# A change to a kernel

A Trainium2 kernel in Tile for eight cores. Each change is traced through the code before it is run; then its result is given, and at the end why.

## The inputs

From the reference program:

~~~python
kernel_name = 'mk_decoder_postln_d1_seqx_r4_000eb5'
~~~

The reference program's inputs, by name, type and shape, before any split over the cores:

~~~text
x: bfloat16 [1, 2048, 256]
ctx_1024: bfloat16 [1, 1601, 256]
L0_attn_Wq: bfloat16 [256, 512]
L0_attn_Wk: bfloat16 [256, 512]
L0_attn_Wv: bfloat16 [256, 512]
L0_attn_Wo: bfloat16 [512, 256]
L0_attn_bo: bfloat16 [256]
L0_xattn_Wq: bfloat16 [256, 256]
L0_xattn_bq: bfloat16 [256]
L0_xattn_Wk: bfloat16 [256, 256]
L0_xattn_bk: bfloat16 [256]
L0_xattn_Wv: bfloat16 [256, 256]
L0_xattn_bv: bfloat16 [256]
L0_xattn_Wo: bfloat16 [256, 256]
L0_xattn_bo: bfloat16 [256]
L0_ffn_gate_w: bfloat16 [16, 256]
L0_ffn_w1: bfloat16 [16, 128, 256]
L0_ffn_w3: bfloat16 [16, 128, 256]
L0_ffn_w2: bfloat16 [16, 256, 128]
L0_ffn_sw1: bfloat16 [128, 256]
L0_ffn_sw3: bfloat16 [128, 256]
L0_ffn_sw2: bfloat16 [256, 128]
~~~

## The kernel

This version passes the check below. Parts that the changes do not touch are left out, as marked.

~~~python
from concourse import bass, mybir
from concourse.masks import make_identity
BF = mybir.dt.bfloat16
F16 = mybir.dt.float16
F32 = mybir.dt.float32
I32 = mybir.dt.int32
ALU = mybir.AluOpType
ACT = mybir.ActivationFunctionType
AX = mybir.AxisListType
ENG = mybir.EngineType
GROUPS = [list(range(8))]
P = 128
NH = 16
HD = 16
NK = 1601
NCH = 13
EPS = 1e-5
SAFE_LO = 1e-25
SAFE_HI = 1e25
def input_shard_spec():
    c = ("core_a", "core_b", "hbm")
    return {
        "x": (None, c, None),
        "L0_ffn_w1": (c, None, None),
        "L0_ffn_w3": (c, None, None),
        "L0_ffn_w2": (c, None, None),
        "L0_attn_Wo": (("core_a", "core_b"), "hbm"),
    }
def kernel(tc, ins, outs):
    nc = tc.nc
    out = outs[0]
    with (
        tc.sbuf_pool(name="cst", bufs=1) as cst,
        tc.sbuf_pool(name="wk", bufs=2) as wk,
        tc.sbuf_pool(name="w1", bufs=1) as w1,
        tc.sbuf_pool(name="pp", bufs=3) as pp,
        tc.psum_pool(name="ps_s", bufs=1) as ps_s,
# ... lines 38 to 40 left out
    ):
        BANK = 2048
        turn = [0]
        def bank(name, b, w=512):
            return ps_s.tile([P, w], F32, name=name, offset=b * BANK)
        def big(name):
            turn[0] ^= 2
            return bank(name, turn[0], 1024)
        def misc(name, shape=(P, 512), dt=F32):
            return ps_m.tile(list(shape), dt, name=name, tag="m")
        def sb(name, shape, dt):
            return cst.tile(list(shape), dt, name=name)
# ... lines 53 to 72 left out
        def wload(eng, dst, key):
            eng.dma_start(out=dst[:], in_=ins[key].rearrange("(a p) f -> p a f", p=P))
# ... lines 75 to 87 left out
        wload(nc.sync, wxo, "L0_xattn_Wo")
        ident = sb("ident", [P, P], BF)
        make_identity(nc, ident[:])
        for i, k in enumerate(("L0_xattn_bq", "L0_xattn_bk", "L0_xattn_bv")):
            nc.gpsimd.dma_start(out=bias[:, i, :], in_=ins[k].rearrange("(a p) -> p a", p=P))
        nc.gpsimd.dma_start(out=bob[:], in_=ins["L0_attn_bo"].rearrange("(o f) -> o f", o=1).to_broadcast([P, 256]))
        nc.gpsimd.dma_start(out=bxo[:], in_=ins["L0_xattn_bo"].rearrange("(o f) -> o f", o=1))
        mask = sb("mask", [P, 8, 64], F16)
        nc.gpsimd.memset(mask[:], 1.0)
        nc.gpsimd.affine_select(out=mask[:], in_=mask[:], compare_op=ALU.is_ge, fill=0.0, base=0,
                                pattern=[[-16, 8], [0, 64]], channel_multiplier=1)
        nc.gpsimd.affine_select(out=mask[:], in_=mask[:], compare_op=ALU.is_ge, fill=0.0, base=15,
                                pattern=[[16, 8], [0, 64]], channel_multiplier=-1)
        wos32 = sb("wos32", [P, P], F32)
        nc.gpsimd.tensor_copy(wos32[:], wos)
        biasf = sb("biasf", [P, 3, 2], F32)
        nc.gpsimd.tensor_copy(biasf[:], bias[:])
        mhalf = sb("mhalf", [P, 2], F32)
        nc.gpsimd.memset(mhalf[:], -0.5)
        KVW = 2 * 192 + 2 * NH * 17
        kvm = sb("kvm", [P, KVW], F16)
        ktm = kvm[:, 0:384].rearrange("p (h f) -> p h f", h=2)
        vm = kvm[:, 384:KVW].rearrange("p (u h e) -> p u h e", u=2, h=NH)
        vL = sb("vL", [P, NH, 17], F16)
        nc.gpsimd.memset(vm[:, :, :, 16:17], 1.0)
        nc.gpsimd.memset(vL[:, :, 16:17], 1.0)
        for src, dst in ((ins["L0_ffn_w1"], w1n), (ins["L0_ffn_w3"], w3n)):
            nc.sync.dma_start(out=dst[:, 0:2, :], in_=src.rearrange("e h c -> h e c"))
        for e in range(2):
            nc.sync.dma_start(out=w2n[:, e, :, :], in_=ins["L0_ffn_w2"][e].rearrange("(a p) h -> p a h", p=P))
        nc.sync.dma_start(out=w1n[:, 2, :], in_=ins["L0_ffn_sw1"][:, :])
        nc.sync.dma_start(out=w3n[:, 2, :], in_=ins["L0_ffn_sw3"][:, :])
        nc.sync.dma_start(out=w2n[:, 2, :, :], in_=ins["L0_ffn_sw2"].rearrange("(a p) h -> p a h", p=P))
        nc.gpsimd.dma_start(out=gwn[:], in_=ins["L0_ffn_gate_w"][:, :])
        warm = sb("warm", [P, 512], BF)
        nc.vector.memset(warm[:], 0.0)
        ones = sb("ones", [P, P], BF)
        nc.vector.memset(ones[:], 1.0)
        onesf = sb("onesf", [P, 1], F32)
        nc.vector.memset(onesf[:], 1.0)
        ident16 = sb("ident16", [P, P], F16)
        nc.vector.tensor_copy(ident16[:], ident[:])
        identf = sb("identf", [P, P], F32)
        def layernorm_tail(st, rs):
            mv = wk.tile([P, 2], F32, name="mv", tag="mv")
            y = wk.tile([P, 1], F32, name="y", tag="y")
            hv = wk.tile([P, 1], F32, name="hv", tag="hv")
            nc.vector.bn_aggr(mv[rs, :], st[rs, :])
            nc.vector.tensor_scalar(hv[rs, :], mv[rs, 1:2], EPS, None, ALU.add)
            nc.gpsimd.tensor_tensor(y[rs, :], hv[rs, :], mhalf[rs, 0:1], ALU.pow)
            return mv, y
        def layernorm_parts(src, rs):
            st = wk.tile([P, 6], F32, name="st", tag="st")
            nc.vector.bn_stats(st[rs, :], src)
            return layernorm_tail(st, rs)
        man = tc.manual_schedule(engines={ENG.PE, ENG.Activation, ENG.DVE, ENG.SP, ENG.Pool})
        man.__enter__()
        pw = big("pwarm")
        for _ in range(6):
            nc.tensor.matmul(pw[:, 0:512], warm[:, 0:P], warm[:], start=True, stop=True)
        xT = sb("xT", [P, 2, 256], BF)
        pt = misc("pxT", (P, 2, 256), BF)
        for t in range(2):
            for a in range(2):
                nc.tensor.transpose(pt[:, a, t * P:(t + 1) * P], xs[:, t, a * P:(a + 1) * P], ident[:])
        nc.vector.tensor_copy(xT[:, :, 0:P], pt[:, :, 0:P])
        nc.vector.tensor_copy(xT[:, :, P:256], pt[:, :, P:256])
        ek = sb("ek", [P, 2, 512], BF)
        vv = sb("vv", [P, 2, 512], F16)
        pk = big("pk")
        pv = big("pv")
        for dst, w in ((pk, wak), (pv, wav)):
            for t in range(2):
                for a in range(2):
                    nc.tensor.matmul(dst[:, t * 512:(t + 1) * 512], xT[:, a, t * P:(t + 1) * P], w[:, a, :], start=a == 0, stop=a == 1)
        for t in range(2):
            nc.scalar.activation(ek[:, t, :], pk[:, t * 512:(t + 1) * 512], ACT.Exp)
        for t in range(2):
            nc.vector.tensor_copy(vv[:, t, :], pv[:, t * 512:(t + 1) * 512])
        cT = sb("cT", [P, 2, 256], BF)
        cTL = sb("cTL", [P, 2, 65], BF)
        KTL = sb("KTL", [P, 2, 65], F16)
        ptc = misc("ptc", (P, 2, 256), BF)
        for a in range(2):
            for u in range(2):
                nc.tensor.transpose(ptc[:, a, u * P:(u + 1) * P], cAB[:, u, a * P:(a + 1) * P], ident[:])
        nc.scalar.copy(cT[:], ptc[:])
        pcs = [ps_o.tile([P, 260], F32, name="pcA", tag="o"), ps_y.tile([P, 260], F32, name="pcB", tag="y")]
        cx = sb("cx", [P, 4, 2, 65], F32)
        for j in range(4):
            pc = pcs[j // 2]
            for t in range(2):
                nc.tensor.matmul(pc[:, 256 + j % 2:257 + j % 2], ek[:, t, j * P:(j + 1) * P], ones[:, 0:1], start=t == 0, stop=t == 1)
            for t in range(2):
                nc.tensor.matmul(pc[:, (j % 2) * P:(j % 2) * P + P], vv[:, t, j * P:(j + 1) * P], ek[:, t, j * P:(j + 1) * P], start=t == 0, stop=t == 1)
        for g, eng in enumerate((nc.vector.tensor_copy, nc.scalar.copy)):
            pc = pcs[g]
            eng(cx[:, 2 * g:2 * g + 2, :, 64:65], pc[:, 256:258].unsqueeze(2).unsqueeze(3).to_broadcast([P, 2, 2, 1]))
# ... lines 186 to 198 left out
        for hf in range(2):
            nc.vector.tensor_scalar(ktm[:, hf, :], pk2[:, hf, 0:192], biasf[:, 1, hf:hf + 1], None, ALU.add)
        pv2 = misc("pv2", (P, 2, 256))
        for u in range(2):
# ... lines 203 to 205 left out
        KVg = cst.tile([P, 8, KVW], F16, name="KVg", tag="KVg")
        KTg = KVg[:, :, 0:384].rearrange("p r (h f) -> p r h f", h=2)
        vg = KVg[:, :, 384:KVW].rearrange("p r (u h e) -> p r u h e", u=2, h=NH)
        eq = cst.tile([P, 2, 512], F32, name="eq", tag="eq")
        qn = sb("qn", [P, 2, 512], F16)
        qT = sb("qT", [P, 4, 256], F16)
        NDEN = 49
# ... lines 213 to 221 left out
        def eqv(t):
            return eq[:, t, :].rearrange("p (h d) -> p h d", h=8)
        def qsum(t):
            nc.vector.tensor_reduce(sq[:, t, :], eqv(t), AX.X, ALU.add)
            nc.vector.reciprocal(rq[:, t, :], sq[:, t, :])
        def qmul(t):
            nc.vector.tensor_tensor(qn[:, t, :].rearrange("p (h d) -> p h d", h=8), eqv(t),
                                    rq[:, t, :].unsqueeze(2).to_broadcast([P, 8, 64]), ALU.mult)
        def qtrans(t):
            pt = misc("pqT", (P, 4, P), F16)
            for j in range(4):
                nc.tensor.transpose(pt[:, j, :], qn[:, t, j * P:(j + 1) * P], ident16[:])
            nc.scalar.copy(qT[:, :, t * P:(t + 1) * P], pt[:])
        wmine = sb("wmine", [P, 2, 768], BF)
        wsh = sb("wsh", [P, 768], BF)
        def wtrans(e, eng):
            dst = wmine[:, e, :] if e < 2 else wsh[:, :]
            pt = misc("pw", (P, 768), BF)
            for a in range(2):
                nc.tensor.transpose(pt[:, a * P:(a + 1) * P], w1n[:, e, a * P:(a + 1) * P], ident[:])
                nc.tensor.transpose(pt[:, 256 + a * P:256 + (a + 1) * P], w3n[:, e, a * P:(a + 1) * P], ident[:])
                nc.tensor.transpose(pt[:, 512 + a * P:512 + (a + 1) * P], w2n[:, e, a, :], ident[:])
            if eng == 0:
                nc.vector.tensor_copy(dst[:, 0:512], pt[:, 0:512])
                nc.vector.tensor_scalar(dst[:, 512:768], pt[:, 512:768], 0.5, None, ALU.mult)
            else:
                nc.scalar.copy(dst[:, 0:512], pt[:, 0:512])
                nc.scalar.activation(dst[:, 512:768], pt[:, 512:768], ACT.Copy, scale=0.5)
        wtrans(0, 1)
        cs = sb("cs", [P, 65], F32)
        rs = sb("rs", [P, 1], F32)
        g16 = sb("g16", [P, P], F16)
        qsum(0)
        nc.vector.tensor_reduce(cs[:], ca[:].rearrange("p r f -> p f r"), AX.X, ALU.add)
        nc.vector.reciprocal(rs[:], cs[:, 64:65])
        qmul(0)
        pG = misc("pG")
        for h in range(2):
            hs = slice(h * 64, h * 64 + 64)
            nc.tensor.matmul(pG[hs, 0:P], cs[hs, 0:64], wos32[hs, :], start=True, stop=True)
        nc.vector.tensor_scalar(g16[:], pG[:, 0:P], rs[:], 0.125, ALU.mult, ALU.mult)
        Gall = sb("Gall", [P, 8, P], F16)
# ... lines 264 to 267 left out
        with tc.collective(replica_groups=GROUPS, shared_outs=[KVg[:]], sems=1) as cc:
            (recv,) = cc.sems
            cc.remote_dma_broadcast_einops(KVg[:], kvm[:], remote_sem=recv, repeat="R p f -> S p R f")
            cc.wait_inc(recv, 16, acquire=[KVg[:]])
        nc.gpsimd.tensor_copy(den[:, 48:49], cs[:, 64:65])
        bvb = sb("bvb", [P, 2], BF)
        crow = sb("crow", [1, 256], BF)
# ... lines 275 to 278 left out
        KB = sb("KB", [P, 2, 4, P], F16)
        vB = sb("vB", [P, 4, NH, 17], F16)
        def warmup(tile, c, w=512):
            for _ in range(c):
                nc.tensor.matmul(tile[:, 0:w], warm[:, 0:P], warm[:, 0:w], start=True, stop=True)
        pwd = big("pwarm2")
        ptl = misc("ptl", (P, 2, P), BF)
        for a in range(2):
            nc.tensor.transpose(ptl[:, a, 0:65], cL[0:65, a * P:(a + 1) * P], ident[0:65, 0:65])
        nc.scalar.copy(cTL[:], ptl[:, :, 0:65])
        qtrans(0)
        wtrans(1, 1)
# ... lines 291 to 293 left out
        for t in range(2):
            pa = (ps_o, ps_y)[t].tile([P, 256], F32, name="pa%d" % t, tag="oy"[t])
            nc.tensor.matmul(pa[:], ident[:], xs[:, t, :], start=True, stop=False)
            nc.tensor.matmul(pa[:], ones[0:1, :], bob[0:1, :], start=False, stop=False)
            pas.append(pa)
        qtrans(1)
# ... lines 300 to 302 left out
        QT = sb("QT", [P, 2, 2, P], F16)
        Qm = cst.tile([P, 4, 2, 8, 64], F16, name="Qm", tag="Qm")
        def attn1(t):
            for j in range(4):
                nc.tensor.matmul(pas[t][:], qT[:, j, t * P:(t + 1) * P],
                                 Gall[:, 2 * j:2 * j + 2, :].rearrange("p r f -> p (r f)"), start=False, stop=j == 3)
        def post1c(t):
            pt = misc("px1T", (P, 2, P), F16)
            for a in range(2):
                nc.tensor.transpose(pt[:, a, :], x16[:, t, a * P:(a + 1) * P], ident16[:])
            nc.vector.tensor_copy(x1T[:, t, :, :], pt[:])
        def qproj(t):
            pq = misc("pQT")
            for hf in range(2):
                for a in range(2):
                    nc.tensor.matmul(pq[:, hf * P:(hf + 1) * P], wxq[:, a, hf * P:(hf + 1) * P], x1T[:, t, a, :], start=a == 0, stop=a == 1)
            for hf in range(2):
                nc.vector.tensor_scalar(QT[:, t, hf, :], pq[:, hf * P:(hf + 1) * P], biasf[:, 0, hf:hf + 1], None, ALU.add)
        def qmask(i, eng):
            t, u = divmod(i, 2)
            for hf in range(2):
                eng.tensor_tensor(Qm[:, i, hf, :, :], mask[:], QT[:, t, hf, u * 64:(u + 1) * 64].unsqueeze(1).to_broadcast([P, 8, 64]), ALU.mult)
        def xapply(t, mv, y):
            nc.vector.tensor_scalar(x1[:, t, :], pas[t][:], mv[:, 0:1], y[:], ALU.subtract, ALU.mult)
            nc.gpsimd.tensor_tensor(x1[:, t, :], x1[:, t, :], crb[:], ALU.add)
        attn1(0)
        attn1(1)
# ... lines 330 to 337 left out
        for hf in range(2):
            nc.scalar.activation(KTL[:, hf, :], pl[:, hf * 65:hf * 65 + 65], ACT.Identity, bias=biasf[:, 1, hf:hf + 1])
        nc.scalar.copy(vL[0:65, :, 0:16], pl[0:65, 256:512].rearrange("p (h d) -> p h d", d=HD))
        pr = misc("pr")
        for a in range(2):
            nc.tensor.matmul(pr[0:1, 0:256], bvb[:, a:a + 1], wxo[:, a, :], start=a == 0, stop=a == 1)
        nc.vector.tensor_tensor(crow[:], pr[0:1, 0:256], bxo[:], ALU.add)
        warmup(pwd, 5)
        nc.vector.tensor_scalar(x16[:, 0, :], pas[0][:], mva[:, 0:1], ya[:], ALU.subtract, ALU.mult)
        post1c(0)
        pq0 = misc("pQ0", (P, P))
        pq1 = misc("pQ1", (P, P))
        for hf, pq in enumerate((pq0, pq1)):
            for a in range(2):
                nc.tensor.matmul(pq[:], wxq[:, a, hf * P:(hf + 1) * P], x1T[:, 0, a, :], start=a == 0, stop=a == 1)
        QT1 = sb("QT1", [P, P], F16)
        nc.vector.tensor_scalar(QT[:, 0, 0, :], pq0[:], biasf[:, 0, 0:1], None, ALU.add)
        nc.scalar.activation(QT1[:], pq1[:], ACT.Identity, bias=biasf[:, 0, 1:2])
        for hf, q in enumerate((QT[:, 0, 0, 0:64], QT1[:, 0:64])):
            nc.vector.tensor_tensor(Qm[:, 0, hf, :, :], mask[:], q.unsqueeze(1).to_broadcast([P, 8, 64]), ALU.mult)
        nc.gpsimd.tensor_copy(QT[:, 0, 1, :], QT1[:])
        prb = misc("prb")
        nc.tensor.matmul(prb[:, 0:256], ones[0:1, :], crow[:], start=True, stop=True)
        nc.scalar.copy(crb[:], prb[:, 0:256])
        xapply(0, mva, ya)
# ... lines 363 to 402 left out
        def extract(i, acc):
            t, u = divmod(i, 2)
            us = slice(u * 64, u * 64 + 64)
            rc = S2[:, i, :]
            nc.vector.reciprocal(rc[0:64, :], acc[0:64, :, 16])
            nc.vector.reciprocal(rc[64:128, :], acc[64:128, :, 33])
            obv = ob[:, t, :].rearrange("p (j h d) -> p j h d", h=2, d=HD)
            for h in range(2):
                hs = slice(h * 64, h * 64 + 64)
                nc.vector.tensor_tensor(obv[us, :, h, :], acc[hs, :, 17 * h:17 * h + 16],
                                        rc[hs, :].unsqueeze(2).to_broadcast([64, 8, HD]), ALU.mult)
        yfree = {"free": True}
        uses = []
        def wt(e):
            return wall[:, e // 2, (e % 2) * 768:(e % 2) * 768 + 768] if e < 16 else wsh[:, :]
        def spare(name, shape=(P, 512), dt=F32):
            if yfree["free"]:
                return ps_y.tile(list(shape), dt, name=name, tag="y")
            return misc(name, shape, dt)
        def moe_gen(t, p0, p1, name, sink, ne=2, state=None):
# ... lines 423 to 428 left out
            obT = wk.tile([P, 2, n], F16, name="obT" + name, tag="obT")
# ... lines 430 to 435 left out
            r2 = wk.tile([P, 256], F32, name="r2", tag="r" + name)
            nc.vector.tensor_tensor(r2[rs, :], pa[rs, 0:256], x1[rs, t, :], ALU.add)
            mv, y = layernorm_parts(r2[rs, :], rs)
            yield
            yield
            yield
            yield
            x2 = wk.tile([P, 256], F32, name="x2", tag="x2")
            nc.vector.tensor_scalar(x2[rs, :], r2[rs, :], mv[rs, 0:1], y[rs, :], ALU.subtract, ALU.mult)
            yield
            yield
# ... lines 447 to 449 left out
            x2Tf = wk.tile([P, 2, n], F32, name="x2Tf" + name, tag="x2Tf")
            nc.vector.tensor_copy(x2Tf[:], pt[:])
            x2T = wk.tile([P, 2, n], F16, name="x2T" + name, tag="x2T")
            nc.gpsimd.tensor_copy(x2T[:], x2Tf[:])
            yield
            yield
# ... lines 456 to 458 left out
            lg = wk.tile([P, 16], F32, name="lg", tag="lg")
            nc.vector.tensor_copy(lg[rs, :], pg[rs, 0:16])
            m8 = wk.tile([P, 8], F32, name="m8", tag="m8")
            nc.vector.max(m8[rs, :], lg[rs, :])
            nm = wk.tile([P, 1], F32, name="nm", tag="nm")
            nc.vector.tensor_scalar(nm[rs, :], m8[rs, 0:1], -1.0, None, ALU.mult)
            nc.vector.memset(m8[rs, 4:8], 3.0e38)
            rep = wk.tile([P, 16], F32, name="rep", tag="rep")
            nc.vector.match_replace(rep[rs, :], m8[rs, :], lg[rs, :], -3.0e38)
            groups = [list(range(e, min(e + ne, 17))) for e in range(0, 17, ne)]
            G = len(groups)
            w = ne * n
            hs, ths = {}, {}
            sl = wk.tile([P, 17, n], BF, name="sl", tag="sl")
            Bs = wk.tile([P, 16, n], F16, name="Bs" + name, tag="Bs")
            cw = wk.tile([P, 16], F16, name="cw", tag="cw")
            def hmm(g):
                ph = misc("ph")
                for i, e in enumerate(groups[g]):
                    W = wt(e)
                    for k in range(2):
                        for a in range(2):
                            nc.tensor.matmul(ph[:, k * w + i * n:k * w + (i + 1) * n], W[:, k * 256 + a * P:k * 256 + (a + 1) * P],
                                             x2T[:, a, :], start=a == 0, stop=a == 1)
                hs[g] = ph
            def tanh(g):
                m = len(groups[g]) * n
                ths[g] = wk.tile([P, 256], BF, name="th", tag="th")
                nc.scalar.activation(ths[g][:, 0:m], hs[g][:, 0:m], ACT.Tanh, scale=0.5)
            def flat(tile, g):
                return tile[:, groups[g][0]:groups[g][-1] + 1, :].rearrange("p e q -> p (e q)")
            def act(g):
                m = len(groups[g]) * n
                nc.vector.scalar_tensor_tensor(flat(sl, g), ths[g][:, 0:m], 1.0, hs[g][:, 0:m], ALU.add, ALU.mult)
                nc.vector.tensor_tensor(flat(sl, g), flat(sl, g), hs[g][:, w:w + m], ALU.mult)
            def spread():
                pcw = ps_y.tile([16, n], F16, name="pcw", tag="y")
                nc.tensor.transpose(pcw[:], cw[rs, :], ident16[rs, rs])
                cwT = wk.tile([16, n], F16, name="cwT", tag="cwT")
                nc.vector.tensor_copy(cwT[:], pcw[:])
                uses.append(0)
                dr = nc.dram_tensor("cw_%s%d" % (name, len(uses)), [16, n], F16)
                nc.sync.dma_start(out=dr[:, :], in_=cwT[:])
                nc.sync.dma_start(out=Bs[:].rearrange("p e q -> p (e q)"),
                                  in_=dr[:, :].rearrange("e q -> (e q)").rearrange("(o f) -> o f", o=1).to_broadcast([P, 16 * n]))
# ... lines 504 to 507 left out
            for g in range(G):
                if g == 1:
                    el = wk.tile([P, 16], F32, name="el", tag="el")
# ... lines 511 to 513 left out
                if g == 1:
                    s4 = wk.tile([P, 1], F32, name="s4", tag="s4")
                    sel = wk.tile([P, 16], F32, name="sel", tag="sel")
                    nc.vector.scalar_tensor_tensor(sel[rs, :], rep[rs, :], -2.9e38, el[rs, :], ALU.is_le, ALU.mult, accum_out=s4[rs, :])
                    nc.vector.reciprocal(s4[rs, :], s4[rs, :])
                    nc.vector.tensor_scalar(cw[rs, :], sel[rs, :], s4[rs, :], None, ALU.mult)
                act(g)
                if g + 1 < G:
# ... lines 522 to 527 left out
                yield
            yfree["free"] = False
            py = ps_y.tile([P, 256], F32, name="py", tag="y")
            pyT = py[:, 0:2 * n].rearrange("p (a q) -> p a q", a=2)
            quads = [list(range(e, min(e + 4, 17))) for e in range(0, 17, 4)]
            for c in range(len(quads) + 1):
                yield
                if c > 0:
                    for e in quads[c - 1]:
                        for a in range(2):
                            nc.tensor.matmul(pyT[:, a, :], wt(e)[:, 512 + a * P:512 + (a + 1) * P], sl[:, e, :],
                                             start=(e == 0 and a == 0), stop=e == 16, skip_group_check=True)
                if c < 4:
                    v = sl[:, 4 * c:4 * c + 4, :]
                    nc.vector.tensor_tensor(v, v, Bs[:, 4 * c:4 * c + 4, :], ALU.mult)
                yield
            yT = wk.tile([P, 2, n], BF, name="yT" + name, tag="yT")
            nc.scalar.copy(yT[:], pyT)
            yfree["free"] = True
            state["py_free"] = True
            yield
            yield
            pz = spare("pz", (P, 256), BF)
            for a in range(2):
                nc.tensor.transpose(pz[0:n, a * P:(a + 1) * P], yT[:, a, :], ident[:])
            state["pz"] = True
            yield
            r3 = wk.tile([P, 256], F32, name="r3", tag="r" + name)
            nc.vector.tensor_tensor(r3[rs, :], pz[0:n, 0:256], x2[rs, :], ALU.add)
            st = wk.tile([P, 6], F32, name="st3", tag="st")
            nc.vector.bn_stats(st[rs, :], r3[rs, :])
            yield
            mv, y = layernorm_tail(st, rs)
            yield
            yield
            yo = wk.tile([P, 256], BF, name="yo", tag="yo")
            nc.vector.tensor_scalar(yo[rs, :], r3[rs, :], mv[rs, 0:1], y[rs, :], ALU.subtract, ALU.mult)
            sink(t, rs, name, yo)
            yield
        def moe_tail(t, p0, p1, name, sink):
            rs = slice(p0, p1)
            n = p1 - p0
            pa = bank("pa2", 0)
            pd = bank("pdum", 1)
            nc.tensor.matmul(pa[rs, 0:256], identf[rs, rs], x1[rs, t, :], start=True, stop=False)
            warmup(pd, 1)
            yield
# ... lines 575 to 577 left out
            obT = w1.tile([P, 2, n], F16, name="obT" + name, tag="obT")
            nc.vector.tensor_copy(obT[:], pt[:])
            warmup(pd, 1)
            for a in range(2):
                nc.tensor.matmul(pa[rs, 0:256], obT[:, a, :], wxo[:, a, :], start=False, stop=a == 1)
            yield
            mv, y = layernorm_parts(pa[rs, 0:256], rs)
            warmup(pd, 8)
            yield
            x2 = w1.tile([P, 256], F32, name="x2", tag="x2")
            nc.vector.tensor_scalar(x2[rs, :], pa[rs, 0:256], mv[rs, 0:1], y[rs, :], ALU.subtract, ALU.mult)
            pt = misc("px2T", (P, 2, n))
            for a in range(2):
# ... lines 591 to 593 left out
            x2Tf = w1.tile([P, 2, n], F32, name="x2Tf" + name, tag="x2Tf")
            nc.vector.tensor_copy(x2Tf[:], pt[:])
            x2T = w1.tile([P, 2, n], F16, name="x2T" + name, tag="x2T")
            nc.scalar.copy(x2T[:], pt[:])
            pg = misc("pgl")
            for a in range(2):
                nc.tensor.matmul(pg[rs, 0:16], x2Tf[:, a, :], gT[:, a, :], start=a == 0, stop=a == 1)
            groups = [list(range(8)), [16], list(range(8, 12)), list(range(12, 16))]
            ph0, phS, ph2, ph3 = (bank("ph0", 2), bank("ph0b", 3)), ps_o.tile([P, 256], F32, name="phS", tag="o"), bank("ph2", 0), bank("ph3", 1)
            h13 = [((ph0[0], 0), (ph0[1], 0)), ((phS, 0), (phS, n)), ((ph2, 0), (ph2, 4 * n)), ((ph3, 0), (ph3, 4 * n))]
            def hmm(g):
                for i, e in enumerate(groups[g]):
                    W = wt(e)
                    for k, (ph, o) in enumerate(h13[g]):
                        for a in range(2):
                            nc.tensor.matmul(ph[:, o + i * n:o + (i + 1) * n], W[:, k * 256 + a * P:k * 256 + (a + 1) * P],
                                             x2T[:, a, :], start=a == 0, stop=a == 1)
            def cols(g):
                return len(groups[g]) * n
            sls = [w1.tile([P, cols(g)], BF, name="slt%d" % g, tag="slt%d" % g) for g in range(4)]
            acs = [w1.tile([P, cols(g)], BF, name="act%d" % g, tag="act%d" % g) for g in range(4)]
            def h(g, k):
                ph, o = h13[g][k]
                return ph[:, o:o + cols(g)]
            def silu(g):
                nc.scalar.activation(sls[g][:], h(g, 0), ACT.Silu)
            hmm(0)
            yield
            lg = w1.tile([P, 16], F32, name="lg", tag="lg")
            m8 = w1.tile([P, 8], F32, name="m8", tag="m8")
            nm = w1.tile([P, 1], F32, name="nm", tag="nm")
            rep = w1.tile([P, 16], F32, name="rep", tag="rep")
            th = w1.tile([P, 16], F32, name="th", tag="th")
            el = w1.tile([P, 16], F32, name="el", tag="el")
            cw = w1.tile([P, 17], F16, name="cw", tag="cwt")
            rs4 = w1.tile([P, 1], F32, name="rs4", tag="rs4")
            nc.vector.max(m8[rs, :], pg[rs, 0:16])
            nc.vector.tensor_scalar(nm[rs, :], m8[rs, 0:1], -0.5, None, ALU.mult)
            nc.vector.tensor_copy(lg[rs, :], pg[rs, 0:16])
            nc.vector.memset(m8[rs, 4:8], 3.0e38)
            nc.vector.match_replace(rep[rs, :], m8[rs, :], lg[rs, :], -3.0e38)
            nc.scalar.activation(th[rs, :], lg[rs, :], ACT.Tanh, bias=nm[rs, :], scale=0.5)
            silu(0)
            hmm(1)
            yield
            nc.vector.tensor_scalar(el[rs, :], th[rs, :], -1.0, 1.0, ALU.mult, ALU.add)
            nc.vector.reciprocal(el[rs, :], el[rs, :])
            nc.vector.scalar_tensor_tensor(el[rs, :], th[rs, :], 1.0, el[rs, :], ALU.add, ALU.mult)
            nc.vector.scalar_tensor_tensor(cw[rs, 0:16], rep[rs, :], -2.9e38, el[rs, :], ALU.is_le, ALU.mult, accum_out=cw[rs, 16:17])
            yield
            silu(1)
            pbs = [misc("pbA"), misc("pbB")]
            Bs = w1.tile([P, 17, n], F16, name="Bs" + name, tag="Bst")
            py = bank("py", 2)
            def spread(es):
                for e in es:
                    dst = pbs[e // 8][:, (e % 8) * n:(e % 8 + 1) * n] if e < 16 else phS[:, 128:128 + n]
                    nc.tensor.matmul(dst, cw[rs, e:e + 1].to_broadcast([n, P]), ident16[rs, rs], start=True, stop=True)
            def dve(stage, g):
                if stage == 1:
                    nc.vector.tensor_tensor(sls[g][:], sls[g][:], h(g, 1), ALU.mult)
                else:
                    e0 = groups[g][0]
                    nc.vector.tensor_tensor(acs[g][:], sls[g][:], Bs[:, e0:e0 + len(groups[g]), :].rearrange("p e q -> p (e q)"), ALU.mult)
            def down(g):
                for i, e in enumerate(groups[g]):
                    nc.tensor.matmul(py[rs, 0:256], acs[g][:, i * n:(i + 1) * n], wt(e)[:, 512:768], start=e == 0, stop=e == 15)
            dve(1, 0)
            dve(1, 1)
            spread(range(16))
            spread([16])
            nc.scalar.copy(Bs[:, 0:8, :].rearrange("p e q -> p (e q)"), pbs[0][:])
            nc.scalar.copy(Bs[:, 16, :], phS[:, 128:128 + n])
            hmm(2)
            nc.scalar.copy(Bs[:, 8:16, :].rearrange("p e q -> p (e q)"), pbs[1][:])
            silu(2)
            dve(2, 0)
            dve(2, 1)
            hmm(3)
            silu(3)
            yield
            dve(1, 2)
            dve(2, 2)
            dve(1, 3)
            dve(2, 3)
            nc.vector.tensor_scalar(rs4[rs, :], cw[rs, 16:17], 0.5, None, ALU.mult)
            nc.vector.reciprocal(rs4[rs, :], rs4[rs, :])
            down(0)
            yield
            for g in range(1, 4):
                down(g)
            yield
            r3 = w1.tile([P, 256], F32, name="r3", tag="r" + name)
            nc.vector.scalar_tensor_tensor(r3[rs, :], py[rs, 0:256], rs4[rs, :], x2[rs, :], ALU.mult, ALU.add)
            st = w1.tile([P, 6], F32, name="st", tag="st")
            nc.vector.bn_stats(st[rs, :], r3[rs, :])
            yield
            mv, y = layernorm_tail(st, rs)
            yo = w1.tile([P, 256], BF, name="yo", tag="yo")
            nc.vector.tensor_scalar(yo[rs, :], r3[rs, :], mv[rs, 0:1], y[rs, :], ALU.subtract, ALU.mult)
            sink(t, rs, name, yo)
            yield
        oview = out[0].rearrange("(r p t) c -> p r t c", r=8, t=2)
        yalls = [sb("yall%d" % t, [P, 8, 256], BF) for t in range(2)]
        def gather_out(t, rs, name, yo):
            yall = yalls[t]
            with tc.collective(replica_groups=GROUPS, shared_outs=[yall[rs]], sems=1) as cc:
                (recv,) = cc.sems
                cc.remote_dma_broadcast_einops(yall[rs], yo[rs, :], remote_sem=recv, repeat="R p f -> S p R f")
                cc.wait_inc(recv, 16, acquire=[yall[rs]])
            nc.sync.dma_start(out=oview[rs, :, t, :], in_=yall[rs])
        ORDER = [12] + list(range(12))
        units = [(i, j) for i in range(4) for j in ORDER]
        def kl(j, hf):
            if j < 8:
                return KTg[:, j, hf, 0:P]
            if j < 12:
                return KB[:, hf, j - 8, :]
            return KTL[:, hf, :]
        def vr(j, q):
            v = vg[:, j, 0, 2 * q:2 * q + 2, :] if j < 8 else vB[:, j - 8, 2 * q:2 * q + 2, :] if j < 12 else vL[0:65, 2 * q:2 * q + 2, :]
            return v.rearrange("p h e -> p (h e)")
        pes = {}
        accs = {}
        scs = {}
        def score(k):
            i, j = units[k]
            n = P if j < 12 else 65
            b = k % 2 * 2
            scs[k] = [bank("sc", b, 1024)] if k < 12 else [bank("sc0", b), bank("sc1", b + 1)]
            for hf in range(2):
                t = scs[k][0][0:n, hf * 512:(hf + 1) * 512] if k < 12 else scs[k][hf][0:n, :]
                nc.tensor.matmul(t, kl(j, hf), Qm[:, i, hf, :, :].rearrange("p h q -> p (h q)"), start=True, stop=True)
            pes[k] = pp.tile([P, NH, 64], BF, name="pe", tag="pe")
        def expo(k, x):
            n = P if units[k][1] < 12 else 65
            if x < len(scs[k]):
                w = 1024 // len(scs[k])
                nc.scalar.activation(pes[k][0:n].rearrange("p h q -> p (h q)")[:, x * w:(x + 1) * w], scs[k][x][0:n, :], ACT.Exp, scale=0.25)
        def pvmm(k):
            i, j = units[k]
            n = P if j < 12 else 65
            if j == ORDER[0]:
                accs[i] = ps_o.tile([P, 8, 34], F32, name="acc", tag="o")
            for q in range(8):
                nc.tensor.matmul(accs[i][:, q, :], pes[k][0:n, 2 * q:2 * q + 2, :].rearrange("p h q -> p (h q)"),
                                 vr(j, q),
                                 start=(j == ORDER[0] and q == 0), stop=j == ORDER[-1], skip_group_check=True)
        prep = prep_gen()
        bg = []
        def step(gs):
            for g in list(gs):
                try:
                    next(g)
                except StopIteration:
                    if g in bg:
                        bg.remove(g)
        state = {"py_free": False}
        N = len(units)
        for k in range(2):
            score(k)
            expo(k, 0)
        for k in range(N):
# ... lines 757 to 761 left out
            if k == N - 1:
                tail = moe_tail(1, 64, 128, "t", gather_out)
                next(tail)
            if j == ORDER[-1]:
                extract(i, accs[i])
            if k < N - 2:
                step(bg)
                step(bg)
            if k + 2 < N:
                expo(k + 2, 1)
            step([prep])
            if j == ORDER[-1]:
                if i < 3:
                    bg.append(moe_gen(i // 2, (i % 2) * 64, (i % 2) * 64 + 64, "ab"[i % 2], gather_out, ne=2 if i < 2 else 3, state=state if i == 2 else None))
        dummy = w1.tile([P, 1], F32, name="dummy", tag="dummy")
        nc.scalar.activation(dummy[:], warm[:, 0:1], ACT.Silu)
        def flags():
            nc.vector.tensor_scalar(okg[:], den[:], SAFE_LO, None, ALU.is_ge)
            nc.vector.scalar_tensor_tensor(okg[:], den[:], SAFE_HI, okg[:], ALU.is_le, ALU.mult)
            nc.vector.tensor_reduce(cnt[:], okg[:].unsqueeze(1).to_broadcast([P, 2, NDEN]), AX.X, ALU.add)
            with tc.collective(replica_groups=GROUPS, shared_outs=[cntall[:]], sems=1) as cc:
                (recv,) = cc.sems
                cc.remote_dma_broadcast_einops(cntall[:], cnt[:], remote_sem=recv, repeat="R p f -> S p R f")
                cc.wait_inc(recv, 16, acquire=[cntall[:]])
        last = bg[-1:]
        def bgs(c):
            for _ in range(c):
                step(last)
        okg = sb("okg", [P, NDEN], F32)
        cnt = sb("cnt", [P, 2], F32)
        cntall = sb("cntall", [P, 8, 2], F32)
        bad = sb("bad", [1, 1], I32)
        next(tail)
        bgs(1)
        next(tail)
        bgs(2)
        next(tail)
        while bg[0] is not last[0]:
            step(bg[0:1])
        bgs(2)
        next(tail)
        bgs(2)
        flags()
        next(tail)
        bgs(4)
        next(tail)
        next(tail)
        while not state["py_free"]:
            step(last)
        next(tail)
        while "pz" not in state:
            step(last)
        bgs(2)
        next(tail)
        next(tail)
        while bg:
            step(bg)
        for _ in tail:
            pass
        pb = misc("pbad")
        nc.tensor.matmul(pb[0:1, 0:16], onesf[:, 0:1], cntall[:].rearrange("p r f -> p (r f)"), start=True, stop=True)
        tot = wk.tile([1, 1], F32, name="tot", tag="tot")
        nc.vector.tensor_reduce(tot[:], pb[0:1, 0:16], AX.X, ALU.add)
        nc.vector.tensor_scalar(bad[:], tot[:], float(2 * 8 * P * NDEN) - 0.5, None, ALU.is_lt)
        vbad = nc.values_load(bad[0:1, 0:1], min_val=0, max_val=1)
        man.__exit__(None, None, None)
        def exact():
            def fb(name, shape, dt=F32):
                return cst.tile(list(shape), dt, name="fb_" + name)
            wxq32, wxo_ = fb("wxq32", [P, 2, 256]), wxo
            nc.vector.tensor_copy(wxq32[:], wxq[:])
            maskc = fb("maskc", [P, 8])
            nc.vector.tensor_copy(maskc[:], mask[:, :, 0])
            xTa = cst.tile([P, 2, 16, P], BF, name="fb_xTa", tag="Qm")
            for i in range(16):
                r, t = divmod(i, 2)
                pt = misc("fxT", (P, 2, P), BF)
                for a in range(2):
                    nc.tensor.transpose(pt[:, a, :], xwall[:, r, t * 256 + a * P:t * 256 + (a + 1) * P], ident[:])
                nc.vector.tensor_copy(xTa[:, :, i, :], pt[:])
            K32 = fb("K32", [P, 2, NCH, P])
            V32 = cst.tile([P, NCH, 256], F32, name="fb_V32", tag="KVg")
            for j in range(NCH):
                n = P if j < 12 else 65
                cf = wk.tile([P, 256], BF, name="fcf", tag="yo")
                if n < P:
                    nc.vector.memset(cf[:], 0.0)
                nc.sync.dma_start(out=cf[0:n, :], in_=cin[j * P:j * P + n, :])
                pt = misc("fcT", (P, 2, P), BF)
                for a in range(2):
                    nc.tensor.transpose(pt[:, a, :], cf[:, a * P:(a + 1) * P], ident[:])
                cfT = wk.tile([P, 2, P], BF, name="fcfT", tag="th")
                nc.vector.tensor_copy(cfT[:], pt[:])
                pk = misc("fK")
                for hf in range(2):
                    for a in range(2):
                        nc.tensor.matmul(pk[:, hf * P:(hf + 1) * P], wxk[:, a, hf * P:(hf + 1) * P], cfT[:, a, :], start=a == 0, stop=a == 1)
                for hf in range(2):
                    nc.vector.tensor_scalar(K32[:, hf, j, :], pk[:, hf * P:(hf + 1) * P], biasf[:, 1, hf:hf + 1], None, ALU.add)
                pv = misc("fV")
                for a in range(2):
                    nc.tensor.matmul(pv[:, 0:256], cfT[:, a, :], wxv[:, a, :], start=a == 0, stop=a == 1)
                nc.vector.tensor_copy(V32[:, j, :], pv[:, 0:256])
            G32 = cst.tile([P, 4, 256], F32, name="fb_G32", tag="eq")
# ... lines 866 to 870 left out
            for j in range(4):
# ... lines 872 to 877 left out
                nc.vector.tensor_reduce(kst[:, 0:1], kT[:], AX.X, ALU.max)
                nc.vector.tensor_scalar(kst[:, 1:2], kst[:, 0:1], -1.0, None, ALU.mult)
                nc.scalar.activation(kT[:], kT[:], ACT.Exp, bias=kst[:, 1:2])
                nc.vector.tensor_reduce(kst[:, 2:3], kT[:], AX.X, ALU.add)
                nc.vector.reciprocal(kst[:, 3:4], kst[:, 2:3])
                pcx = ps_o.tile([P, P], F32, name="fpc", tag="o")
                for i in range(16):
# ... lines 885 to 888 left out
                    ev = wk.tile([P, 2 * P], F32, name="fev", tag="r")
# ... lines 890 to 894 left out
                for h in range(2):
                    hs = slice(h * 64, h * 64 + 64)
                    nc.tensor.matmul(pg[hs, 0:256], c32[hs, hs], wo32[hs, :], start=True, stop=True)
                nc.vector.tensor_scalar(G32[:, j, :], pg[:, 0:256], kst[:, 3:4], 0.125, ALU.mult, ALU.mult)
            xbf = fb("xbf", [P, 256], BF)
# ... lines 900 to 911 left out
            ALLR = slice(0, P)
            with tc.For_i(0, 8, 1) as r:
                for t in range(2):
                    nc.vector.tensor_copy(xbf[:], xwall[:, bass.ds(r, 1), t * 256:(t + 1) * 256].rearrange("p o c -> p (o c)"))
                    nc.vector.tensor_tensor(x32[:], xbf[:], bob[:], ALU.add)
                    pt = misc("fxi", (P, 2, P), BF)
                    for a in range(2):
                        nc.tensor.transpose(pt[:, a, :], xbf[:, a * P:(a + 1) * P], ident[:])
                    nc.vector.tensor_copy(xTi[:], pt[:])
                    pq = misc("fq")
# ... lines 922 to 926 left out
                    nc.scalar.activation(q32[:], q32[:], ACT.Exp)
                    nc.vector.tensor_reduce(qst[:, 1, :], q32[:], AX.X, ALU.add)
                    nc.vector.reciprocal(qst[:, 2, :], qst[:, 1, :])
                    nc.vector.tensor_tensor(q32[:], q32[:], qst[:, 2, :].unsqueeze(2).to_broadcast([P, 8, 64]), ALU.mult)
# ... lines 931 to 937 left out
                    r1 = wk.tile([P, 256], F32, name="fr1", tag="r")
                    nc.vector.tensor_tensor(r1[:], pa[:, 0:256], x32[:], ALU.add)
                    mv, y = layernorm_parts(r1[:], ALLR)
                    nc.vector.tensor_scalar(x1f[:], r1[:], mv[:, 0:1], y[:], ALU.subtract, ALU.mult)
                    nc.vector.tensor_tensor(x1[:, t, :], x1f[:], crb[:], ALU.add)
                    pt = misc("fx1", (P, 2, P))
                    for a in range(2):
# ... lines 945 to 950 left out
                    for hf in range(2):
                        nc.vector.tensor_scalar(QT32[:, hf, :], pq[:, hf, :], biasf[:, 0, hf:hf + 1], None, ALU.add)
                    for h in range(NH):
                        hf = h // 8
                        nc.vector.tensor_scalar(Qh[:], QT32[:, hf, :], maskc[:, h % 8:h % 8 + 1], None, ALU.mult)
                        s0, s1 = big("fs0"), big("fs1")
                        for c in range(2):
                            nc.tensor.matmul(s0[:, c * 512:(c + 1) * 512], Qh[:], K32f[:, hf, c * 512:(c + 1) * 512], start=True, stop=True)
                        nc.tensor.matmul(s1[:, 0:512], Qh[:], K32f[:, hf, 1024:1536], start=True, stop=True)
                        nc.tensor.matmul(s1[:, 512:577], Qh[:], K32f[:, hf, 1536:1601], start=True, stop=True)
                        nc.vector.tensor_reduce(hst[:, 0:1], s0[:], AX.X, ALU.max)
                        nc.vector.tensor_reduce(hst[:, 1:2], s1[:, 0:577], AX.X, ALU.max)
                        nc.vector.tensor_tensor(hst[:, 2:3], hst[:, 0:1], hst[:, 1:2], ALU.max)
                        nc.vector.tensor_scalar(hst[:, 3:4], hst[:, 2:3], -0.25, None, ALU.mult)
                        nc.scalar.activation(pf[:, 0:1024], s0[:], ACT.Exp, bias=hst[:, 3:4], scale=0.25)
                        nc.scalar.activation(pf[:, 1024:1601], s1[:, 0:577], ACT.Exp, bias=hst[:, 3:4], scale=0.25)
                        nc.vector.tensor_reduce(hst[:, 4:5], pf[:, 0:1601], AX.X, ALU.add)
                        nc.vector.reciprocal(hst[:, 5:6], hst[:, 4:5])
                        po = ps_o.tile([P, HD], F32, name="fpo", tag="o")
                        for g in range(4):
# ... lines 971 to 976 left out
                            pT = wk.tile([P, 4, P], F32, name="fpT", tag="fpT")
                            nc.vector.tensor_copy(pT[0:n, 0:w, :], pt[0:n, 0:w, :])
                            for c in range(w):
                                j = 4 * g + c
                                nc.tensor.matmul(po[:], pT[0:n, c, :], V32[0:n, j, h * HD:(h + 1) * HD], start=j == 0, stop=j == NCH - 1)
                        nc.vector.tensor_scalar(ob[:, t, h * HD:(h + 1) * HD], po[:], hst[:, 5:6], None, ALU.mult)
                    def store(t, rs, name, yo):
                        nc.sync.dma_start(out=oview[rs, bass.ds(r, 1), t, :].rearrange("p o c -> p (o c)"), in_=yo[rs, :])
                    for u in range(2):
                        for _ in moe_gen(t, u * 64, u * 64 + 64, "ab"[u], store):
                            pass
        with tc.If(vbad == 1, preferred_fallthrough_block=False):
            exact()
~~~

## The check

Each version is built for the chip and then run in the instruction-level simulator with its race detector on. The run must end, and the outputs must be finite and agree with the reference within bounds. A version can fail by a data race, a semaphore race, a deadlock, NaN or inf, wrong values, a read of memory that it has not written, or a refusal by the build. The simulator fills memory that was never written with NaN and refuses most reads of bytes that still belong to an earlier tile. Tile gives a tile its slot at its first write; tiles of one tag take their slots in the order in which the code first writes them, while other ready work may be reordered; a deadlock over slots is found when the kernel is built. The race detector takes semaphore waits and drains, with what follows from them, as order. Queue order serves between TensorE's matmuls and transposes, except in the row-tile case below; on another engine it does not order a compute instruction's write after an earlier compute instruction's read, whatever the distance. It also counts as data races, when nothing orders them, two engines on one PSUM bank and 32-partition quadrant, reads included; two matmuls from different row tiles of one tiling mode into one bank and quadrant; and two Pool instructions in which different Q7 cores both read or both write the same 16 partitions, the cores being counted from each operand's start partition. A wait on an engine's compute instruction covers its earlier compute instructions. Most reads of SBUF or PSUM bytes last written under another tensor's name are refused, padding included.

## Change 1, to the kernel above

~~~diff
--- before.py
+++ after.py
@@ -131,10 +131,8 @@
         def layernorm_tail(st, rs):
             mv = wk.tile([P, 2], F32, name="mv", tag="mv")
             y = wk.tile([P, 1], F32, name="y", tag="y")
-            hv = wk.tile([P, 1], F32, name="hv", tag="hv")
             nc.vector.bn_aggr(mv[rs, :], st[rs, :])
-            nc.vector.tensor_scalar(hv[rs, :], mv[rs, 1:2], EPS, None, ALU.add)
-            nc.gpsimd.tensor_tensor(y[rs, :], hv[rs, :], mhalf[rs, 0:1], ALU.pow)
+            nc.gpsimd.tensor_scalar(y[rs, :], mv[rs, 1:2], EPS, -0.5, ALU.add, ALU.pow)
             return mv, y
         def layernorm_parts(src, rs):
             st = wk.tile([P, 6], F32, name="st", tag="st")
~~~

### Trace

1. Single hunk, inside `layernorm_tail`. The `hv` tile (tag "hv", pool wk, bufs=2, [P,1] F32) is gone. The DVE add of EPS is gone. The Pool `tensor_tensor(... ALU.pow)` reading `hv` and `mhalf` becomes a Pool `tensor_scalar` reading `mv[rs, 1:2]` with immediates EPS and -0.5, writing `y[rs, :]`. Tags "mv" and "y" keep shape and count. No PSUM bank and no hand-made semaphore is named.

2. Arithmetic. Elsewhere the file writes `tensor_scalar(g16[:], pG[:, 0:P], rs[:], 0.125, ALU.mult, ALU.mult)` and `tensor_scalar(el[rs, :], th[rs, :], -1.0, 1.0, ALU.mult, ALU.add)`: out, in, first scalar, second scalar, first op, second op. So the new line gives (var + 1e-5) ** -0.5. The old pair gave the same base and the exponent from `nc.gpsimd.memset(mhalf[:], -0.5)`. The fp32 rounding of `hv` in SBUF is at most a last-place matter. With var = 0 the base is 1e-5, positive, so the pow is finite (about 316). Values close.

3. Is the operand legal on Pool? `mv` comes from wk, an sbuf_pool, so the Trainium skill's bar on GpSimd in PSUM is not touched. `mv[rs, 1:2]` is F32 at byte 4 of the row, a multiple of 4 as the alignment rule for operands asks. Both operands start at the same partition (0 or 64). The pow itself already ran on Pool as `tensor_tensor`; whether the two-op scalar form admits it there the Trainium skill does not say. The ops and immediates are the ordinary ones for the instruction, and no printed rule refuses it. This remains a small residual risk of H.

4. Who writes `mv[rs, 1:2]` before the Pool read? `nc.vector.bn_aggr(mv[rs, :], st[rs, :])` writes both columns for exactly `rs`, under the tile's own name. For the tail, rs = 64:128: rows 64-127 are written and rows 64-127 are read. For a full-range call all 128 are. No byte outside the write is read. The cross-engine edge DVE to Pool was on `hv` and is now on `mv`; Tile records the access and emits the wait. Manual scheduling fixes order, and the passing code already relies on generated waits there, as `hv` carries no explicit semaphore.

5. Could an `mv` slot be overwritten while Pool still reads? Two slots, calls 1, 2, 3: call 3 reuses slot 0, and its DVE `bn_aggr` is the first write. The release of call 1's tile depends on all accessors, now with DVE's `mv[rs, 0:1]` reader and Pool's `tensor_scalar` among them. The later consumer `nc.vector.tensor_scalar(x2[rs, :], ..., mv[rs, 0:1], y[rs, :], ...)` waits for `y`, which Pool writes in that very instruction. Thus Pool's read of `mv` is finished before that DVE consumer starts, and the release adds the wait besides. The overwrite is ordered.

6. Can Pool cores clash between two calls? Take a full-range call: core 4 reads partitions 64-79. A later call at rs = 64:128 has core 0 reading 64-79. If both land in one `mv` slot, the second read follows `bn_aggr` of the later tile, which follows the release of the earlier, including Pool's completed read. A wait stands between. For different slots the bytes differ, but the rule counts partitions, not bytes, so this alone does not rule out a clash. `y` writes alternate in the same way, with its DVE reader between generations, as before. Two reads of `mhalf` by different cores disappear, so one shared read-only buffer less is in play.

7. Deadlock? The removed block held one DVE write of `hv`, its slot waits, and one DVE to Pool edge. The new chain is bn_aggr on DVE, then Pool, then the consumer on DVE. Each waits only for something earlier in written order. Tag "mv" has the tail and one moe generator alive together: `hold` of two tiles was already needed, since both generators keep `mv` until their apply, and `y` has the same count. No lifetime lengthens, because Pool's read ends before the apply.

8. Leftovers. `mhalf` is still allocated and filled, with no printed reader now; an unread buffer harms nothing. `hv` has no other printed use. The left-out parts of moe_gen, moe_tail and prep_gen may call the helper, and its return of `mv, y` is unchanged. In `exact()`, `layernorm_parts(r1[:], ALLR)` inside the loop passes full range and follows step 4.

9. Weighing. No fault was found. The riskiest new access is Pool's read of `mv[rs, 1:2]` against the later `bn_aggr` in that slot; it closes through the DVE apply that takes `y[rs, :]`. The remaining doubt is the legality of pow in Pool's scalar form. The forecast is that the version passes.

Verdict before the run: it passes the check (chance of passing: 84 in 100).

### Result

The version was refused by the build.

~~~text
AssertionError: tensor_scalar on nc.gpsimd: op0=add and op1=pow must each be one of bypass, add, subtract, mult, max, min, is_equal, is_gt, is_ge, is_le, is_lt, the Pool engine's TENSOR_SCALAR op set (neuron-cc: NCC_IXCG966 "Instruction engine check failed (Pool)"; a bit-vector op pair is a Vector-engine-only form there, NCC_IBIR766). not_equal and the bit-vector ops run on nc.vector.tensor_scalar; divide, pow, mod and abs_max on neither engine's tensor_scalar
~~~

## Trying a fix

The build refuses the new line `nc.gpsimd.tensor_scalar(y[rs, :], mv[rs, 1:2], EPS, -0.5, ALU.add, ALU.pow)`. The message accepts its op0=add but not its op1=pow, and says that pow is in neither engine's `tensor_scalar`, so moving the line to DVE would not help. Step 3 of the trace left this form as a doubt. The removed code computed pow on Pool with `tensor_tensor`, taking the exponent from `mhalf`, and that form built. A repair can return pow to that form and still keep the EPS add off DVE and `hv` out of the pool. A Pool `tensor_scalar` with add alone can write var + EPS into `y`, and `tensor_tensor` can raise `y` in place. `mhalf` is still filled with -0.5. No other printed `tensor_scalar` uses pow.

~~~diff
--- before.py
+++ after.py
@@ -133,5 +133,6 @@
             y = wk.tile([P, 1], F32, name="y", tag="y")
             nc.vector.bn_aggr(mv[rs, :], st[rs, :])
-            nc.gpsimd.tensor_scalar(y[rs, :], mv[rs, 1:2], EPS, -0.5, ALU.add, ALU.pow)
+            nc.gpsimd.tensor_scalar(y[rs, :], mv[rs, 1:2], EPS, None, ALU.add)
+            nc.gpsimd.tensor_tensor(y[rs, :], y[rs, :], mhalf[rs, 0:1], ALU.pow)
             return mv, y
         def layernorm_parts(src, rs):
~~~

Add alone is in the listed set, and the pow form is the one that passed before. The new risk is Pool reading back its own write of `y`. Both instructions use the same `rs`, so each core meets only its own partitions, and Tile records the dependence. A later call reuses a slot only after the DVE reader of `y`. No tile is added and the arithmetic is that of the original pair, so a pass is likely. Chance of passing: 93 in 100.

The patched version passed the check.

The run confirms that `add` alone is accepted in Pool's `tensor_scalar`, and that `pow` in `tensor_tensor` passes with `y` as its input and output. It does not show behaviour on a chip, where the patched version was not run. The patch cures the fault for the check. The EPS add stays on Pool and `hv` stays removed; the part given up is the single fused Pool instruction, now two. No other printed line needs mending.

## Why change 1 failed

The deciding rule comes from the build's message: each op of Pool's `tensor_scalar` must be in the set that the message lists, and `pow` is in neither engine's `tensor_scalar`. Before the change, `pow` appeared in the printed code only in `nc.gpsimd.tensor_tensor(y[rs, :], hv[rs, :], mhalf[rs, 0:1], ALU.pow)`, so the scalar form's op set was never put to the test with it.

On a chip. The build refuses this version, so no program exists and nothing reaches a chip.

The trace in hindsight. Step 3 went wrong. It raised the question of the two-op scalar form, then closed with "The ops and immediates are the ordinary ones for the instruction, and no printed rule refuses it". That treats a missing rule as leave. That `pow` ran in Pool's `tensor_tensor` says nothing of `tensor_scalar`, a different instruction with its own op set.

The printed code gave a warning: it fills `mhalf` with -0.5 to feed a two-tensor `pow`, though `tensor_scalar` takes immediates, and no printed `tensor_scalar` on any engine uses `pow`. This is a strong hint, not proof. The EPS add on DVE and the `hv` tile gave no such hint: the patched version passes without them.

Step 2's arithmetic holds, but its examples `g16` and `el` are both `nc.vector` lines and show only argument order. Step 7 quotes `hold`, a name that the printed code does not contain. Step 9 rightly named the form of `pow` as the remaining doubt, but gave it too little weight.

To carry over. When a change puts an ALU op into another instruction or onto another engine, check that op against what that instruction accepts on that engine; `pow` is accepted in Pool's `tensor_tensor` here, and in neither engine's `tensor_scalar`.
